# A change to a kernel

A Trainium2 kernel in raw Bass. Each change is traced through the code before it is run; then its result is given, and at the end why.

## The inputs

From the reference program:

~~~python
kernel_name = 'mk_macaron_d1_jaxref_r4_767e16'
_drawn_inputs = setup_inputs
def setup_inputs(seed: int=0):
    np.random.seed(seed)
    _w = jnp.asarray
    def _L0_attn_setup():
        import jax, jax.numpy as jnp
        import numpy as np
        EMBED = 256
        HEADS = 16
        key = jax.random.key(seed)
        ks = jax.random.split(key, 6)
        N, S = (1, 1024)
        half = EMBED // 2
        x = jax.random.normal(ks[0], (N, S, EMBED), dtype=jnp.float32)
        Wq = jax.random.normal(ks[1], (half, half), dtype=jnp.float32) * 0.02
        Wk = jax.random.normal(ks[2], (half, half), dtype=jnp.float32) * 0.02
        Wv = jax.random.normal(ks[3], (half, half), dtype=jnp.float32) * 0.02
        Wo = jax.random.normal(ks[4], (EMBED, half), dtype=jnp.float32) * 0.02
        bo = jnp.zeros((EMBED,), dtype=jnp.float32)
        return {'x': x, 'Wq': Wq, 'Wk': Wk, 'Wv': Wv, 'Wo': Wo, 'bo': bo}
    _L0_attn_in = _L0_attn_setup()
    def _L0_ffn_setup():
        import jax, jax.numpy as jnp
        import numpy as np
        B, N, D = (4, 512, 256)
        SPARSITY = 0.01
        key = jax.random.key(seed)
        k1, k2, k3 = jax.random.split(key, 3)
        x = jax.random.normal(k1, (B, N, D), dtype=jnp.float32)
        spatial = jax.random.normal(k2, (D, D), dtype=jnp.float32) * 0.02
        freq = jnp.fft.fft(spatial, axis=-1)
        k = int(D * SPARSITY)
        mag = jnp.abs(freq)
        kth = jax.lax.top_k(mag, k)[0][:, -1:]
        w_sparse = jnp.where(mag >= kth, freq, 0.0 + 0j)
        bias = jax.random.normal(k3, (D,), dtype=jnp.float32) * 0.01
        return {'x': x, 'w_freq_real': jnp.real(w_sparse).astype(jnp.float32), 'w_freq_imag': jnp.imag(w_sparse).astype(jnp.float32), 'bias': bias}
    _L0_ffn_in = _L0_ffn_setup()
    _d = {'L0_attn_x': _L0_attn_in['x'], 'L0_attn_Wq': _L0_attn_in['Wq'], 'L0_attn_Wk': _L0_attn_in['Wk'], 'L0_attn_Wv': _L0_attn_in['Wv'], 'L0_attn_Wo': _L0_attn_in['Wo'], 'L0_attn_bo': _L0_attn_in['bo'], 'L0_ffn_w_freq_real': _L0_ffn_in['w_freq_real'], 'L0_ffn_w_freq_imag': _L0_ffn_in['w_freq_imag'], 'L0_ffn_bias': _L0_ffn_in['bias']}
    _x0 = _d['L0_attn_x']
    _d['L0_attn_x'] = jax.random.normal(jax.random.fold_in(jax.random.key(seed), 1), (8, 512, 256), dtype=_x0.dtype)
    del _x0
    return _d
def setup_inputs(seed=0):
    import zlib
    import numpy as np
    out = dict(_drawn_inputs(seed))
    spreads = {'L0_attn_bo': (0.0, 0.1)}
    factors = {'L0_attn_Wq': 8.0,
     'L0_attn_Wk': 8.0,
     'L0_attn_Wv': 8.0,
     'L0_attn_Wo': 8.0,
     'L0_ffn_bias': 6.884}
    for name, (base, spread) in spreads.items():
        noise = np.random.default_rng([zlib.crc32(name.encode()), seed]).standard_normal(out[name].shape)
        drawn = base * np.exp(spread * noise) if base else spread * noise
        out[name] = jnp.asarray(drawn.astype(out[name].dtype))
    for name, factor in factors.items():
        out[name] = (out[name] * factor).astype(out[name].dtype)
    return out
~~~

## The kernel

This version passes the check below.

~~~python
import concourse.bass as bass
from concourse import mybir
from contextlib import ExitStack
F32 = mybir.dt.float32
BF16 = mybir.dt.bfloat16
I32 = mybir.dt.int32
ALU = mybir.AluOpType
ACT = mybir.ActivationFunctionType
AX = mybir.AxisListType
B, S, E = 8, 512, 256
H, Dh = 16, 8
HD = H * Dh
P = 128
T = S // P
C = E // P
PARTS = 3
TERMS = PARTS * PARTS
SROW = TERMS * Dh
ROWS = SROW + PARTS
EPS = 1e-5
SCORE_SCALE = 1.0 / float(E // H) ** 0.5
SAFE_SCORE = 60.0
SAFE_PRODUCT = (SAFE_SCORE / SCORE_SCALE) ** 2 / 1.05
NORM_POWER = -0.5
QUADS = 16
PAIRS = 2 * QUADS
PRING = 4
HALF = E // 2 + 1
COL = 32
DEN = 2 * Dh
PREFIX = {0: ["T1_0", "T1_1"], 1: ["F1_0", "F1_1"], 2: ["F1_2", "F1_3"], 4: ["LT"], 5: ["KT"], 6: ["QT"],
          7: ["V"], 8: ["N"], 9: ["NT"]}
SUFFIX = {3: ["WO_0"], 4: ["WO_1"], 5: ["WO_2"], 6: ["WO_3"], 10: ["T3_0"], 11: ["T3_1"],
          12: ["F2_0"], 13: ["F2_1"], 14: ["F2_2"], 15: ["F2_3"]}
GUARD_SLOT = 10
NORM0_SLOT = 11
NPRE = sum(len(v) for v in PREFIX.values())
NSUF = sum(len(v) for v in SUFFIX.values())
FIRST = [(0, "T1_0", 0), (0, "T1_1", 0), (1, "F1_0", 0), (1, "F1_1", 0), (1, "F1_2", 0), (1, "F1_3", 0),
         (2, "LT", 0), (3, "KT", 0), (3, "QT", 0), (3, "N", 0), (3, "V", 0), (3, "NT", 0),
         (4, "T1_0", 1), (4, "T1_1", 1), (4, "F1_0", 1), (4, "F1_1", 1), (4, "F1_2", 1), (4, "F1_3", 1)]
PREFIX_0 = {0: ["LT"], 2: ["KT"], 4: ["QT"], 6: ["V"], 8: ["N"], 9: ["NT"]}
SUFFIX_LAST = {1: ["WO_0"], 2: ["WO_1"], 3: ["WO_2"], 4: ["WO_3"], 6: ["T3_0"], 7: ["T3_1"],
               8: ["F2_0"], 9: ["F2_1"], 10: ["F2_2"], 12: ["F2_3"]}
LAST = [(0, name, B - 1) for name in ("WO_0", "WO_1", "WO_2", "WO_3")] + \
       [(1, name, B - 1) for name in ("T3_0", "T3_1", "F2_0", "F2_1", "F2_2", "F2_3")]
PROLOGUE, EPILOGUE = -1, B
def static(v):
    return isinstance(v, int)
def ring_base(it):
    if static(it) and it <= 0:
        return 0 if it == PROLOGUE else len(FIRST)
    if static(it) and it == EPILOGUE:
        return ring_base(B - 1) + NSUF
    return it * (NPRE + NSUF) + (NPRE - NSUF)
def jobs_of(it):
    if static(it) and it in (PROLOGUE, EPILOGUE):
        return FIRST if it == PROLOGUE else LAST
    pre, suf = PREFIX, SUFFIX
    if static(it) and it == 0:
        pre, suf = PREFIX_0, {}
    if static(it) and it == B - 1:
        pre, suf = {}, SUFFIX_LAST
    return [job for s in range(QUADS)
            for job in [(s, name, it - 1) for name in suf.get(s, [])] + [(s, name, it + 1) for name in pre.get(s, [])]]
def evac_count(name, b, it):
    if static(b) and (name, b) in [job[1:] for job in FIRST]:
        it = PROLOGUE
    jobs = [job[1:] if static(it) else job[1] for job in jobs_of(it)]
    return ring_base(it) + jobs.index((name, b) if static(it) else name) + 1
def quad_units(s):
    g, par, kt = s // 8, (s % 8) // 4, s % 4
    return g, par, kt, [8 * g + 2 * j + par for j in range(4)]
def build_macaron(nc, x, wq_t, wk_t, wv_t, wo_rows, bo, w_re, w_im, bias, cos_tab, sin_tab, ident_in,
                  head_ones_in, out):
    x_v = x.rearrange("b (p t) e -> b p (t e)", t=T)
    out_v = out.rearrange("b (p t) e -> b p (t e)", t=T)
    q_scr = nc.dram_tensor("q_scr", [HD, PARTS, S], BF16, kind="Internal").ap()
    k_scr = nc.dram_tensor("k_scr", [HD, PARTS, PARTS, S], BF16, kind="Internal").ap()
    ctx = ExitStack()
    with ctx:
        def sb(name, shape, dt=F32):
            return ctx.enter_context(nc.sbuf_tensor(name, shape, dt))
        def sem(name):
            return ctx.enter_context(nc.semaphore(name))
        ident = sb("ident", [P, P])
        head_ones = sb("head_ones", [P, 32], BF16)
        cos_sb = sb("cos_sb", [P, C, HALF])
        sin_sb = sb("sin_sb", [P, C, HALF])
        wre_sb = sb("wre_sb", [P, C, E])
        wim_sb = sb("wim_sb", [P, C, E])
        are_t = sb("are_t", [P, C, E])
        aim_t = sb("aim_t", [P, C, E])
        even = [sb(f"even{i}", [P, C, HALF]) for i in range(3)]
        odd = sb("odd", [P, C, HALF])
        half_ffn = sb("half_ffn", [P, C, E])
        wq_sb = sb("wq_sb", [P, HD])
        wk_sb = sb("wk_sb", [P, HD])
        wv_sb = sb("wv_sb", [P, HD])
        wo_sb = sb("wo_sb", [P, E])
        bo_sb = sb("bo_sb", [P, E])
        bias_raw = sb("bias_raw", [P, E])
        waking = sb("waking", [P, S], BF16)
        half_bias = sb("half_bias", [P, E])
        power = sb("power", [P, T])
        x_in = [sb(f"x_in{i}", [P, T, E]) for i in range(2)]
        x1 = [sb(f"x1_{i}", [P, T, E]) for i in range(2)]
        x2 = sb("x2", [P, T, E])
        x_out = sb("x_out", [P, T, E])
        xh = sb("xh", [P, T, E])
        lh = sb("lh", [P, T, HD])
        stats = [sb(f"stats{i}", [P, T, 6]) for i in range(3)]
        mv = [sb(f"mv{i}", [P, T, 2]) for i in range(3)]
        veps = [sb(f"veps{i}", [P, T]) for i in range(3)]
        rstd = [sb(f"rstd{i}", [P, T]) for i in range(3)]
        xT = sb("xT", [P, T, C, P])
        leftT = sb("leftT", [P, S])
        qp = sb("qp", [P, PARTS, S], BF16)
        kp = sb("kp", [P, PARTS, S], BF16)
        rest = sb("rest", [P, S])
        sq_q = sb("sq_q", [P, S], BF16)
        sq_k = sb("sq_k", [P, S], BF16)
        QS = [sb(f"QS{i}", [P, H, S], BF16) for i in range(2)]
        KS = [sb(f"KS{i}", [P, H, S], BF16) for i in range(2)]
        VS = [sb(f"VS{i}", [P, T, H, COL]) for i in range(2)]
        probs = [sb(f"probs{i}", [P, 2, S]) for i in range(PRING)]
        ot_t = sb("ot_t", [P, S // 32, 32])
        recip = sb("recip", [P, S // 32, 2])
        on = sb("on", [P, S // 32, 32])
        otn = sb("otn", [P, S])
        norms = sb("norms", [64, 1])
        norm_row = sb("norm_row", [1, 64])
        norm_prod = sb("norm_prod", [1, H])
        worst = sb("worst", [1, 1])
        safe = sb("safe", [1, 1], I32)
        neg_max = sb("neg_max", [P, T, H])
        shift = sb("shift", [H, PARTS, S], BF16)
        shift_rest = sb("shift_rest", [H, S])
        ones_row = sb("ones_row", [H, S], BF16)
        scores = [ctx.enter_context(nc.psum_tensor(f"scores{i}", [P, 2, S], F32)) for i in range(2)]
        ot = [ctx.enter_context(nc.psum_tensor(f"ot{i}", [P, S], F32)) for i in range(2)]
        misc = [ctx.enter_context(nc.psum_tensor(f"misc{i}", [P, S], F32)) for i in range(2)]
        re_loaded = sem("re_loaded")
        im_loaded = sem("im_loaded")
        ident_loaded = sem("ident_loaded")
        small_loaded = sem("small_loaded")
        x_loaded = [sem(f"x_loaded{i}") for i in range(2)]
        ones_set = sem("ones_set")
        ks_ones = sem("ks_ones")
        consts_set = sem("consts_set")
        bias_set = sem("bias_set")
        ffn_mm = sem("ffn_mm")
        ffn_copied = sem("ffn_copied")
        ffn_summed = sem("ffn_summed")
        misc_ready = sem("misc_ready")
        evacuated = sem("evacuated")
        stats_done = [sem(f"stats_done{i}") for i in range(3)]
        mv_done = [sem(f"mv_done{i}") for i in range(3)]
        veps_done = [sem(f"veps_done{i}") for i in range(3)]
        rstd_done = [sem(f"rstd_done{i}") for i in range(3)]
        normed = [sem(f"normed{i}") for i in range(3)]
        xb_done = sem("xb_done")
        x2b_done = sem("x2b_done")
        qp_step = sem("qp_step")
        kp_step = sem("kp_step")
        sq_done = sem("sq_done")
        x2_begun = sem("x2_begun")
        q_stored = [sem(f"q_stored{g}") for g in range(2)]
        k_stored = [sem(f"k_stored{g}") for g in range(2)]
        rows_loaded = [sem(f"rows_loaded{g}") for g in range(2)]
        guard_step = sem("guard_step")
        shift_zeroed = sem("shift_zeroed")
        waking_set = sem("waking_set")
        max_ready = sem("max_ready")
        max_used = sem("max_used")
        maxT_ready = sem("maxT_ready")
        shift_step = sem("shift_step")
        shift_ready = sem("shift_ready")
        shift_loaded = sem("shift_loaded")
        scores_ready = sem("scores_ready")
        exp_done = sem("exp_done")
        quad_done = sem("quad_done")
        ot_taken = sem("ot_taken")
        ot_step = sem("ot_step")
        otn_ready = sem("otn_ready")
        out_stored = sem("out_stored")
        block = ctx.enter_context(nc.Block())
        def wait(eng, s, value):
            if static(value) and value <= 0:
                return
            eng.wait_ge(s, value)
        def wait_alone(eng, s, value):
            if not static(value):
                value = eng.to_reg(value)
                eng.wait_ge(ones_set, 1)
            wait(eng, s, value)
        def iterations(eng, body):
            body(0, 0)
            with eng.Fori(1, B - 1, 2) as i:
                body(i, 1)
                body(i + 1, 0)
            body(B - 1, 1)
        def half_bank(bank):
            return bank[:, 0:C * HALF].rearrange("p (c e) -> p c e", c=C)
        def bank_of(n, base):
            return misc[(n + (base if static(base) else 0)) % 2]
        def is_first(it):
            return static(it) and it == 0
        def is_last(it):
            return static(it) and it == B - 1
        @block.sync
        def _(sp):
            def load_x(b, par):
                sp.dma_start(x_in[par][:, :, :].rearrange("p t e -> p (t e)"), x_v[b]).then_inc(x_loaded[par], 16)
            def stack_parts(b, par, it):
                halves = [(g, slice(64 * g, 64 * (g + 1)), slice(8 * g, 8 * (g + 1))) for g in range(2)]
                for g, half, heads in halves:
                    wait_alone(sp, kp_step, 3 * (b + 1))
                    wait_alone(sp, rows_loaded[g], 64 * b)
                    sp.dma_start(k_scr[half].rearrange("r i j s -> r i (j s)"),
                                 kp[half, :, :].rearrange("r j s -> r (j s)").unsqueeze(1)
                                 .to_broadcast([64, PARTS, PARTS * S])).then_inc(k_stored[g], 16)
                    wait_alone(sp, qp_step, 3 * (b + 1))
                    sp.dma_start(q_scr[half], qp[half, :, :]).then_inc(q_stored[g], 16)
                    wait_alone(sp, quad_done, QUADS * (b - 1))
                    wait_alone(sp, k_stored[g], 16 * (b + 1))
                    sp.dma_start(KS[par][0:SROW, heads, :],
                                 k_scr[half].rearrange("(h d) i j s -> (d i j) h s", d=Dh)).then_inc(rows_loaded[g], 16)
                    wait_alone(sp, q_stored[g], 16 * (b + 1))
                    for j in range(PARTS):
                        sp.dma_start(QS[par][j:SROW:PARTS, heads, :],
                                     q_scr[half].rearrange("(h d) i s -> (d i) h s", d=Dh)).then_inc(rows_loaded[g], 16)
            def shift_rows(b, par):
                wait_alone(sp, shift_ready, b + 1)
                for j in range(PARTS):
                    sp.dma_start(QS[par][SROW + j:SROW + j + 1, :, :], shift[:, j, :]).then_inc(shift_loaded, 16)
            def store_out(b, it):
                for i in range(2):
                    wait_alone(sp, evacuated, evac_count(f"F2_{2 * i + 1}", b, it))
                    sp.dma_start(out_v[b][:, 2 * i * E:2 * (i + 1) * E],
                                 x_out[:, 2 * i:2 * i + 2, :].rearrange("p t e -> p (t e)")).then_inc(out_stored, 16)
            def store_last_out(b):
                for t in range(T):
                    sp.wait_ge(evacuated, evac_count(f"F2_{t}", b, EPILOGUE))
                    sp.dma_start(out_v[b][:, t * E:(t + 1) * E], x_out[:, t, :]).then_inc(out_stored, 16)
            sp.sem_inc(out_stored, 32)
            sp.dma_start(wre_sb[:, :, :], w_re.rearrange("(c p) e -> p c e", p=P)).then_inc(re_loaded, 16)
            sp.dma_start(wim_sb[:, :, :], w_im.rearrange("(c p) e -> p c e", p=P)).then_inc(im_loaded, 16)
            load_x(0, 0)
            sp.dma_start(bias_raw[:, :], bias.partition_broadcast(P)).then_inc(small_loaded, 16)
            sp.dma_start(bo_sb[:, :], bo.partition_broadcast(P)).then_inc(small_loaded, 16)
            sp.dma_start(wo_sb[:, :], wo_rows).then_inc(small_loaded, 16)
            load_x(1, 1)
            sp.wait_ge(ones_set, 1)
            for i in range(2):
                for j in range(PARTS):
                    sp.dma_start(KS[i][SROW + j:SROW + j + 1, :, :], ones_row[:, :]).then_inc(ks_ones, 16)
            stack_parts(0, 0, PROLOGUE)
            def body(it, par):
                if not (static(it) and it + 2 >= B):
                    wait_alone(sp, evacuated, ring_base(it))
                    load_x(it + 2, par)
                if not is_last(it):
                    stack_parts(it + 1, 1 - par, it)
                    shift_rows(it + 1, 1 - par)
                if not is_first(it):
                    store_out(it - 1, it)
            body(0, 0)
            with sp.Fori(1, B - 3, 2) as i:
                body(i, 1)
                body(i + 1, 0)
            for it in range(B - 3, B):
                body(it, it % 2)
            store_last_out(B - 1)
            sp.wait_ge(out_stored, 32 * B + 16 * T)
        @block.gpsimd
        def _(pool):
            nc.gpsimd.memset(ones_row[:, :], 1.0).then_inc(ones_set, 1)
            nc.gpsimd.memset(power[:, :], NORM_POWER).then_inc(consts_set, 1)
            for i in range(2):
                nc.gpsimd.memset(VS[i][:, :, :, :], 0.0).then_inc(consts_set, 1)
            pool.wait_ge(consts_set, 3)
            for i in range(2):
                for par in range(2):
                    nc.gpsimd.memset(VS[i][:, :, par::2, DEN + Dh * par:DEN + Dh * (par + 1)], 1.0).then_inc(consts_set, 1)
            def rstd_of(k, count, tiles=slice(0, T)):
                wait_alone(pool, mv_done[k], count)
                nc.gpsimd.tensor_scalar(veps[k][:, tiles], mv[k][:, tiles, 1], EPS, None, ALU.add).then_inc(veps_done[k], 1)
                wait(pool, veps_done[k], count)
                nc.gpsimd.tensor_tensor(rstd[k][:, tiles], veps[k][:, tiles], power[:, tiles], ALU.pow).then_inc(rstd_done[k], 1)
            def add_bias(buf, done, k, count, tiles=slice(0, T)):
                wait(pool, normed[k], count)
                nc.gpsimd.tensor_tensor(buf[:, tiles, :], buf[:, tiles, :],
                                        half_bias[:, :].unsqueeze(1).to_broadcast([P, tiles.stop - tiles.start, E]),
                                        ALU.add).then_inc(done, 1)
            def square(parts, sq, step, b):
                wait(pool, step, 3 * b + 1)
                nc.gpsimd.tensor_tensor(sq[:, :], parts[:, 0, :], parts[:, 0, :], ALU.mult).then_inc(sq_done, 1)
            rstd_of(0, 1)
            pool.wait_ge(small_loaded, 16 * 7)
            nc.gpsimd.tensor_scalar(half_bias[:, :], bias_raw[:, :], 0.5, None, ALU.mult).then_inc(bias_set, 1)
            pool.wait_ge(bias_set, 1)
            add_bias(x_in[0], xb_done, 0, 1)
            rstd_of(1, 1)
            rstd_of(0, 2)
            square(kp, sq_k, kp_step, 0)
            square(qp, sq_q, qp_step, 0)
            add_bias(x_in[1], xb_done, 0, 2)
            rstd_of(1, 2)
            def body(it, par, tail=True):
                if not is_first(it) and not is_last(it):
                    rstd_of(1, it + 2)
                if not is_last(it):
                    square(kp, sq_k, kp_step, it + 1)
                if not is_first(it):
                    rstd_of(2, it)
                if not is_last(it):
                    square(qp, sq_q, qp_step, it + 1)
                if not is_first(it):
                    add_bias(x2, x2b_done, 2, it)
                if tail:
                    rstd_of(0, it + 3)
                    add_bias(x_in[par], xb_done, 0, it + 3)
            body(0, 0)
            with pool.Fori(1, B - 3, 2) as i:
                body(i, 1)
                body(i + 1, 0)
            for it in range(B - 3, B):
                body(it, it % 2, tail=it + 2 < B)
            for i in range(2):
                rstd_of(2, B + i, slice(2 * i, 2 * i + 2))
            for i in range(2):
                add_bias(x2, x2b_done, 2, B + i, slice(2 * i, 2 * i + 2))
        @block.scalar
        def _(act):
            act.dma_start(cos_sb[:, :, :], cos_tab.rearrange("(c p) e -> p c e", p=P)).then_inc(re_loaded, 16)
            act.dma_start(sin_sb[:, :, :], sin_tab.rearrange("(c p) e -> p c e", p=P)).then_inc(im_loaded, 16)
            act.dma_start(ident[:, :], ident_in).then_inc(ident_loaded, 16)
            act.dma_start(head_ones[:, :], head_ones_in).then_inc(small_loaded, 16)
            act.dma_start(wq_sb[:, :], wq_t).then_inc(small_loaded, 16)
            act.dma_start(wk_sb[:, :], wk_t).then_inc(small_loaded, 16)
            act.dma_start(wv_sb[:, :], wv_t).then_inc(small_loaded, 16)
            for piece, bank, copy in ((1, scores[0][:, 0], even[0]), (3, scores[1][:, 0], even[1])):
                act.wait_ge(ffn_mm, piece)
                nc.scalar.copy(copy[:, :, :], half_bank(bank)).then_inc(ffn_copied, 1)
            for piece, bank, copy in ((5, scores[0][:, 0], even[2]), (6, scores[0][:, 1], odd)):
                act.wait_ge(ffn_mm, piece)
                nc.scalar.mul(copy[:, :, :], half_bank(bank), 0.5 / E).then_inc(ffn_copied, 1)
            act.wait_ge(shift_ready, 1)
            for j in range(PARTS):
                act.dma_start(QS[0][SROW + j:SROW + j + 1, :, :], shift[:, j, :]).then_inc(shift_loaded, 16)
            def body(b, par):
                for u in range(PAIRS):
                    wait(act, scores_ready, PAIRS * b + u + 1)
                    wait(act, quad_done, QUADS * b + (u - PRING) // 2 + 1)
                    nc.scalar.activation(probs[u % PRING][:, :, :], scores[u % 2][:, :, :], ACT.Exp,
                                         scale=SCORE_SCALE).then_inc(exp_done, 1)
            iterations(act, body)
        @block.tensor
        def _(pe):
            mm = nc.tensor.matmul
            def spectral(bank, lhsT, rhs):
                for m in range(C):
                    for c in range(C):
                        last = mm(bank[:, m * HALF:(m + 1) * HALF], lhsT[:, c, m * P:(m + 1) * P], rhs[:, c, :],
                                  start=c == 0, stop=c == C - 1)
                last.then_inc(ffn_mm, 1)
            def keep_awake(n, bank=ot[1][:, :]):
                for _ in range(n):
                    mm(bank, waking[:, 0:P], waking[:, :], start=True, stop=True)
            pe.wait_ge(waking_set, 1)
            keep_awake(8)
            pe.wait_ge(re_loaded, 32)
            spectral(scores[0][:, 0], wre_sb, cos_sb)
            pe.wait_ge(im_loaded, 32)
            spectral(scores[0][:, 1], wim_sb, sin_sb)
            spectral(scores[1][:, 0], wim_sb, cos_sb)
            spectral(scores[1][:, 1], wre_sb, sin_sb)
            def job(name, n, base, b, it):
                bank = bank_of(n, base)
                def after(done):
                    (wait_alone if name == "NT" else wait)(pe, evacuated, evac_count(done, b, it))
                (wait_alone if name in ("N", "NT") else wait)(pe, evacuated, base + n - 1)
                kind, i = name[:2], int(name[-1]) if "_" in name else 0
                if kind in ("T1", "T3"):
                    wait(pe, normed[0 if kind == "T1" else 2], b + 1 + (i if static(it) and it == EPILOGUE else 0))
                    for t in range(2):
                        for c in range(C):
                            last = nc.tensor.transpose(bank[:, (C * t + c) * P:(C * t + c + 1) * P],
                                                       xh[:, 2 * i + t, c * P:(c + 1) * P], ident[:, :])
                elif kind in ("F1", "F2"):
                    after(("T1" if kind == "F1" else "T3") + f"_{i // 2}")
                    for c in range(C):
                        last = mm(bank[:, 0:E], xT[:, i, c, :], half_ffn[:, c, :], start=c == 0, stop=c == C - 1)
                elif kind == "WO":
                    wait(pe, otn_ready, b + 1)
                    last = mm(bank[:, 0:E], otn[:, i * P:(i + 1) * P], wo_sb[:, :], start=True, stop=True)
                elif name == "LT":
                    wait(pe, normed[1], b + 1)
                    for t in range(T):
                        last = nc.tensor.transpose(bank[:, t * P:(t + 1) * P], lh[:, t, :], ident[:, :])
                elif name in ("QT", "KT"):
                    after("LT")
                    last = mm(bank[:, :], (wq_sb if name == "QT" else wk_sb)[:, :], leftT[:, :], start=True, stop=True)
                elif name == "V":
                    for t in range(T):
                        last = mm(bank[:, t * HD:(t + 1) * HD], leftT[:, t * P:(t + 1) * P], wv_sb[:, :],
                                  start=True, stop=True)
                elif name == "N":
                    wait_alone(pe, sq_done, 2 * (b + 1))
                    mm(bank[0:32, :], head_ones[:, :], sq_q[:, :], start=True, stop=True)
                    last = mm(bank[32:64, :], head_ones[:, :], sq_k[:, :], start=True, stop=True)
                elif name == "NT":
                    after("N")
                    last = mm(bank[0:1, 0:64], norms[:, :], ident[0:64, 0:64], start=True, stop=True)
                last.then_inc(misc_ready, 1)
            def score_pair(b, par, u):
                g, _, kt, heads = quad_units(u // 2)
                if u in (0, PAIRS // 2):
                    rows_ready(b, g)
                wait(pe, exp_done, PAIRS * b + u - 1)
                for i in range(2):
                    h = heads[2 * (u % 2) + i]
                    last = mm(scores[u % 2][:, i, :], KS[par][0:ROWS, h, kt * P:(kt + 1) * P],
                              QS[par][0:ROWS, h, :], start=True, stop=True)
                last.then_inc(scores_ready, 1)
            def rows_ready(b, g):
                wait(pe, rows_loaded[g], 64 * (b + 1))
                if g == 0:
                    wait(pe, shift_loaded, 48 * (b + 1))
            def value_quad(b, par, s):
                g, p, kt, heads = quad_units(s)
                if s == 0:
                    wait(pe, evacuated, evac_count("V", 0, PROLOGUE) if is_first(b) else ring_base(b))
                if s % 8 == 0:
                    wait(pe, ot_taken, 2 * b + g - 1)
                wait(pe, exp_done, PAIRS * b + 2 * s + 2)
                for j, h in enumerate(heads):
                    last = mm(ot[g][COL * j:COL * (j + 1), :], VS[par][:, kt, h, :],
                              probs[(2 * s + j // 2) % PRING][:, j % 2, :], start=s % 8 == 0, stop=s % 8 == 7)
                last.then_inc(quad_done, 1)
            def maxima(b, par, base):
                wait_alone(pe, guard_step, 3 * (b + 1))
                small = pe.value_load(safe[0:1, 0:1], min_val=0, max_val=1)
                with pe.If(small == 0):
                    wait(pe, evacuated, base)
                    wait(pe, rows_loaded[0], 64 * (b + 1))
                    wait(pe, rows_loaded[1], 64 * (b + 1))
                    for h in range(H):
                        for t in range(T):
                            n = h * T + t
                            if n >= 2:
                                wait(pe, max_used, H * T * b + n - 1)
                            mm(misc[n % 2][:, :], QS[par][0:SROW, h, t * P:(t + 1) * P], KS[par][0:SROW, h, :],
                               start=True, stop=True).then_inc(max_ready, 1)
                    wait(pe, max_used, H * T * (b + 1))
                    for t in range(T):
                        last = mm(misc[0][0:H, t * P:(t + 1) * P], neg_max[:, t, :], ident[:, :], start=True, stop=True)
                    last.then_inc(maxT_ready, 1)
                    wait(pe, shift_step, 3 * b + 2)
                with pe.Else():
                    pe.sem_inc(max_ready, H * T)
                    pe.sem_inc(maxT_ready, 1)
            def run_jobs(it, s, between={}):
                for n, (at, name, b) in enumerate(jobs_of(it)):
                    if at == s:
                        keep_awake(between.get(name, 0))
                        job(name, n, ring_base(it), b, it)
            pe.wait_ge(ffn_summed, 2)
            spectral(scores[0][:, 0], are_t, cos_sb)
            pe.wait_ge(ffn_summed, 4)
            spectral(scores[0][:, 1], aim_t, sin_sb)
            pe.wait_ge(ident_loaded, 16)
            run_jobs(PROLOGUE, 0)
            pe.wait_ge(ffn_summed, 6)
            pe.wait_ge(small_loaded, 16 * 7)
            pe.wait_ge(consts_set, 7)
            run_jobs(PROLOGUE, 1)
            keep_awake(18)
            run_jobs(PROLOGUE, 2)
            run_jobs(PROLOGUE, 3, between={"N": 7})
            keep_awake(8)
            maxima(0, 0, evac_count("NT", 0, PROLOGUE))
            run_jobs(PROLOGUE, 4)
            keep_awake(4)
            pe.wait_ge(ks_ones, 96)
            score_pair(0, 0, 0)
            score_pair(0, 0, 1)
            def body(it, par):
                for s in range(QUADS):
                    for u in (2 * s + 2, 2 * s + 3):
                        if u < PAIRS:
                            score_pair(it, par, u)
                    if s == QUADS - 1 and not is_last(it):
                        score_pair(it + 1, 1 - par, 0)
                        score_pair(it + 1, 1 - par, 1)
                    value_quad(it, par, s)
                    if s == GUARD_SLOT + 1 and not is_last(it):
                        maxima(it + 1, 1 - par, ring_base(it) + len([1 for job in jobs_of(it) if job[0] <= GUARD_SLOT]))
                    run_jobs(it, s)
            iterations(pe, body)
            keep_awake(8, scores[0][:, 0, :])
            run_jobs(EPILOGUE, 0)
            keep_awake(12, scores[0][:, 0, :])
            run_jobs(EPILOGUE, 1)
        @block.vector
        def _(dve):
            def got(n, base):
                wait(dve, misc_ready, base + n + 1)
            def norm_stats(k, src, t, last):
                ins = nc.vector.bn_stats(stats[k][:, t, :], src[:, t, :])
                if last:
                    ins.then_inc(stats_done[k], 1)
            def norm_moments(k, count, tiles=range(T)):
                wait_alone(dve, stats_done[k], count)
                for t in tiles:
                    last = nc.vector.bn_aggr(mv[k][:, t, :], stats[k][:, t, :])
                last.then_inc(mv_done[k], 1)
            def norm_apply(k, src, dst, width, count, tiles=range(T)):
                wait(dve, rstd_done[k], count)
                for t in tiles:
                    last = nc.vector.tensor_scalar(dst[:, t, 0:width], src[:, t, 0:width], mv[k][:, t, 0:1],
                                                   rstd[k][:, t:t + 1], ALU.subtract, ALU.mult)
                last.then_inc(normed[k], 1)
            def norm0_moments(b, par):
                wait(dve, x_loaded[par], 8 * (b - par) + 16)
                for t in range(T):
                    norm_stats(0, x_in[par], t, t == T - 1)
                norm_moments(0, b + 1)
            def norm0(b, par):
                norm0_moments(b, par)
                norm_apply(0, x_in[par], xh, E, b + 1)
            def split(bank, parts, step, b, count):
                wait(dve, rows_loaded[0], 64 * b)
                wait(dve, rows_loaded[1], 64 * b)
                nc.vector.tensor_copy(parts[:, 0, :], bank[:, :]).then_inc(step, 1)
                wait(dve, step, 3 * b + 1)
                nc.vector.tensor_tensor(rest[:, :], bank[:, :], parts[:, 0, :], ALU.subtract).then_inc(evacuated, 1)
                wait(dve, evacuated, count)
                nc.vector.tensor_copy(parts[:, 1, :], rest[:, :]).then_inc(step, 1)
                wait(dve, step, 3 * b + 2)
                nc.vector.tensor_tensor(parts[:, 2, :], rest[:, :], parts[:, 1, :], ALU.subtract).then_inc(step, 1)
            def evacuate(name, n, base, b, par, it):
                bank = bank_of(n, base)
                got(n, base)
                kind, i = name[:2], int(name[-1]) if "_" in name else 0
                tile = bank[:, 0:E]
                if kind in ("T1", "T3"):
                    nc.vector.tensor_copy(xT[:, 2 * i:2 * i + 2, :, :],
                                          bank[:, :].rearrange("p (t c q) -> p t c q", t=2, c=C)).then_inc(evacuated, 1)
                elif kind == "F1":
                    wait(dve, xb_done, b + 1)
                    wait(dve, x2_begun, b - 1)
                    nc.vector.tensor_tensor(x1[par][:, i, :], tile, x_in[par][:, i, :], ALU.add).then_inc(evacuated, 1)
                elif kind == "WO":
                    wait(dve, x2_begun, b + 1)
                    nc.vector.tensor_tensor(x2[:, i, :], tile, x2[:, i, :], ALU.add).then_inc(evacuated, 1)
                elif kind == "F2":
                    wait(dve, x2b_done, b + 1 + (i // 2 if static(it) and it == EPILOGUE else 0))
                    wait(dve, out_stored, 32 * (b + 1))
                    nc.vector.tensor_tensor(x_out[:, i, :], tile, x2[:, i, :], ALU.add).then_inc(evacuated, 1)
                elif name == "LT":
                    nc.vector.tensor_copy(leftT[:, :], bank[:, :]).then_inc(evacuated, 1)
                    if not (static(b) and b == 0):
                        wait(dve, shift_loaded, 48 * b)
                        nc.vector.memset(shift[:, :, :].bitcast(I32), 0).then_inc(shift_zeroed, 1)
                elif name == "QT":
                    split(bank, qp, qp_step, b, base + n + 1)
                elif name == "KT":
                    wait(dve, sq_done, 2 * b)
                    split(bank, kp, kp_step, b, base + n + 1)
                elif name == "V":
                    if not (static(b) and b < 2):
                        wait(dve, quad_done, QUADS * (b - 1))
                    for r in range(2):
                        last = nc.vector.tensor_copy(
                            VS[par][:, :, r::2, Dh * r:Dh * (r + 1)],
                            bank[:, :].rearrange("p (t h r d) -> p t h r d", t=T, r=2, d=Dh)[:, :, :, r, :])
                    last.then_inc(evacuated, 1)
                elif name == "N":
                    nc.vector.reduce_max(norms[:, :], bank[0:64, :], AX.X).then_inc(evacuated, 1)
                elif name == "NT":
                    nc.vector.tensor_copy(norm_row[:, :], bank[0:1, 0:64]).then_inc(evacuated, 1)
                    wait(dve, evacuated, base + n + 1)
                    nc.vector.tensor_tensor(norm_prod[:, :], norm_row[:, 0:H], norm_row[:, 32:32 + H], ALU.mult).then_inc(guard_step, 1)
                    wait(dve, guard_step, 3 * b + 1)
                    nc.vector.reduce_max(worst[:, :], norm_prod[:, :], AX.X).then_inc(guard_step, 1)
                    wait(dve, guard_step, 3 * b + 2)
                    nc.vector.tensor_scalar(safe[:, :], worst[:, :], SAFE_PRODUCT, None, ALU.is_le).then_inc(guard_step, 1)
            def normalize(b, g):
                wait(dve, quad_done, QUADS * b + 8 * (g + 1))
                nc.vector.transpose(ot_t[:, :, :].rearrange("p c r -> p (c r)"), ot[g][:, :]).then_inc(ot_taken, 1)
                wait(dve, ot_taken, 2 * b + g + 1)
                nc.vector.reciprocal(recip[:, :, :], ot_t[:, :, DEN::Dh]).then_inc(ot_step, 1)
                wait(dve, ot_step, 4 * b + 2 * g + 1)
                wait(dve, otn_ready, b)
                nc.vector.tensor_tensor(on[:, :, DEN * g:DEN * (g + 1)].rearrange("p c (r d) -> p c r d", d=Dh),
                                        ot_t[:, :, 0:DEN].rearrange("p c (r d) -> p c r d", d=Dh),
                                        recip[:, :, :].unsqueeze(3).to_broadcast([P, S // 32, 2, Dh]),
                                        ALU.mult).then_inc(ot_step, 1)
                if g == 1:
                    wait(dve, ot_step, 4 * b + 4)
                    nc.vector.transpose(otn[:, :], on[:, :, :].rearrange("p c r -> p (c r)")).then_inc(otn_ready, 1)
            def begin_x2(par):
                nc.vector.tensor_tensor(x2[:, :, :], x1[par][:, :, :], bo_sb[:, :].unsqueeze(1).to_broadcast([P, T, E]),
                                        ALU.add).then_inc(x2_begun, 1)
            def guard(b):
                wait_alone(dve, guard_step, 3 * (b + 1))
                wait_alone(dve, shift_zeroed, b + 1)
                small = dve.value_load(safe[0:1, 0:1], min_val=0, max_val=1)
                with dve.If(small == 0):
                    for n in range(H * T):
                        wait(dve, max_ready, H * T * b + n + 1)
                        nc.vector.tensor_reduce(neg_max[:, n % T, n // T:n // T + 1], misc[n % 2][:, :], AX.X, ALU.max,
                                                negate=True).then_inc(max_used, 1)
                    wait(dve, maxT_ready, b + 1)
                    bank = misc[0][0:H, :]
                    nc.vector.tensor_copy(shift[:, 0, :], bank).then_inc(shift_step, 1)
                    wait(dve, shift_step, 3 * b + 1)
                    nc.vector.tensor_tensor(shift_rest[:, :], bank, shift[:, 0, :], ALU.subtract).then_inc(shift_step, 1)
                    wait(dve, shift_step, 3 * b + 2)
                    nc.vector.tensor_copy(shift[:, 1, :], shift_rest[:, :]).then_inc(shift_step, 1)
                    wait(dve, shift_step, 3 * b + 3)
                    nc.vector.tensor_tensor(shift[:, 2, :], shift_rest[:, :], shift[:, 1, :], ALU.subtract).then_inc(shift_ready, 1)
                with dve.Else():
                    dve.sem_inc(shift_step, 3)
                    dve.sem_inc(max_used, H * T)
                    dve.sem_inc(shift_ready, 1)
            def run_jobs(it, par, s):
                for n, (at, name, b) in enumerate(jobs_of(it)):
                    if at != s:
                        continue
                    jpar = b % 2 if static(b) else 1 - par
                    evacuate(name, n, ring_base(it), b, jpar, it)
                    kind = name[:2]
                    if kind not in ("F1", "WO") or (static(it) and it == EPILOGUE):
                        continue
                    k, src = (1, x1[jpar]) if kind == "F1" else (2, x2)
                    i = int(name[-1])
                    for t in ([i - 1] if i else []) + ([i] if i == T - 1 else []):
                        wait(dve, evacuated, evac_count(f"{kind}_{t}", b, it))
                        norm_stats(k, src, t, t == T - 1)
                    if i == T - 1:
                        norm_moments(k, b + 1)
                        if kind == "F1" and not (static(it) and it == PROLOGUE):
                            norm_apply(1, src, lh, HD, b + 1)
            def last_suffix():
                b, jobs, base = B - 1, [job[1] for job in LAST], ring_base(EPILOGUE)
                def take(name):
                    evacuate(name, jobs.index(name), base, b, b % 2, EPILOGUE)
                for i in range(2):
                    tiles = range(2 * i, 2 * i + 2)
                    for t in tiles:
                        take(f"WO_{t}")
                    for t in tiles:
                        wait(dve, evacuated, evac_count(f"WO_{t}", b, EPILOGUE))
                        norm_stats(2, x2, t, t == tiles[-1])
                    norm_moments(2, b + 1 + i, tiles)
                for i in range(2):
                    norm_apply(2, x2, xh, E, b + 1 + i, range(2 * i, 2 * i + 2))
                for name in jobs[T:]:
                    take(name)
            def fold(dst, cosines, sines, low, high, pieces, copies):
                dve.wait_ge(ffn_mm, pieces)
                dve.wait_ge(ffn_copied, copies)
                nc.vector.tensor_tensor(dst[:, :, 0:HALF], cosines[:, :, :], sines, low).then_inc(ffn_summed, 1)
                nc.vector.tensor_tensor(dst[:, :, HALF:E], cosines[:, :, HALF - 2:0:-1], sines[:, :, HALF - 2:0:-1],
                                        high).then_inc(ffn_summed, 1)
            nc.vector.memset(waking[:, :].bitcast(I32), 0).then_inc(waking_set, 1)
            nc.vector.memset(shift[:, :, :].bitcast(I32), 0).then_inc(shift_zeroed, 1)
            dve.wait_ge(consts_set, 7)
            norm0_moments(0, 0)
            fold(are_t, even[0], half_bank(scores[0][:, 1]), ALU.add, ALU.subtract, 2, 1)
            fold(aim_t, even[1], half_bank(scores[1][:, 1]), ALU.subtract, ALU.add, 4, 2)
            norm_apply(0, x_in[0], xh, E, 1)
            fold(half_ffn, even[2], odd[:, :, :], ALU.subtract, ALU.add, 6, 4)
            run_jobs(PROLOGUE, 0, 0)
            run_jobs(PROLOGUE, 0, 1)
            norm0_moments(1, 1)
            norm_apply(1, x1[0], lh, HD, 1)
            run_jobs(PROLOGUE, 0, 2)
            norm_apply(0, x_in[1], xh, E, 2)
            run_jobs(PROLOGUE, 0, 3)
            guard(0)
            run_jobs(PROLOGUE, 0, 4)
            norm_apply(1, x1[1], lh, HD, 2)
            def body(it, par, tail=True):
                for s in range(QUADS):
                    if s == 0 and not is_first(it):
                        normalize(it - 1, 1)
                    run_jobs(it, par, s)
                    if s == (5 if is_last(it) else 7) and not is_first(it):
                        norm_apply(2, x2, xh, E, it)
                    if s == 9:
                        normalize(it, 0)
                    if s == 0 and not is_first(it):
                        begin_x2(1 - par)
                    if s == GUARD_SLOT and not is_last(it):
                        guard(it + 1)
                    if s == NORM0_SLOT and tail:
                        norm0(it + 2, par)
            body(0, 0)
            with dve.Fori(1, B - 3, 2) as i:
                body(i, 1)
                body(i + 1, 0)
            for it in range(B - 3, B):
                body(it, it % 2, tail=it + 2 < B)
            dve.wait_ge(evacuated, ring_base(EPILOGUE))
            begin_x2((B - 1) % 2)
            normalize(B - 1, 1)
            last_suffix()
def kernel(L0_attn_x, L0_attn_Wq, L0_attn_Wk, L0_attn_Wv, L0_attn_Wo, L0_attn_bo,
           L0_ffn_w_freq_real, L0_ffn_w_freq_imag, L0_ffn_bias):
    import numpy as np
    import concourse.bacc as bacc
    from concourse.bass_utils import run_bass_kernel_spmd
    wo_rows = np.zeros((P, E), np.float32)
    wo = np.asarray(L0_attn_Wo)
    for h in range(H):
        g, j, par = h // 8, (h % 8) // 2, h % 2
        r = COL * j + DEN * g + Dh * par
        wo_rows[r:r + Dh, :] = wo[:, h * Dh:(h + 1) * Dh].T
    angle = 2.0 * np.pi * (np.outer(np.arange(E), np.arange(HALF)) % E) / E
    head_ones = np.zeros((P, 32), np.float32)
    head_ones[np.arange(P), np.arange(P) // Dh] = 1.0
    import ml_dtypes
    arrays = {
        "x": np.ascontiguousarray(L0_attn_x),
        "wq_t": np.ascontiguousarray(np.asarray(L0_attn_Wq).T),
        "wk_t": np.ascontiguousarray(np.asarray(L0_attn_Wk).T),
        "wv_t": np.ascontiguousarray(np.asarray(L0_attn_Wv).T),
        "wo_rows": wo_rows,
        "bo": np.ascontiguousarray(L0_attn_bo),
        "w_re": np.ascontiguousarray(L0_ffn_w_freq_real),
        "w_im": np.ascontiguousarray(L0_ffn_w_freq_imag),
        "bias": np.ascontiguousarray(L0_ffn_bias),
        "cos_tab": np.cos(angle).astype(np.float32),
        "sin_tab": np.sin(angle).astype(np.float32),
        "ident_in": np.eye(P, dtype=np.float32),
        "head_ones_in": head_ones.astype(ml_dtypes.bfloat16),
    }
    nc = bacc.Bacc("TRN2", target_bir_lowering=False, num_devices=1)
    args = [nc.dram_tensor(n, a.shape, mybir.dt.from_np(a.dtype), kind="ExternalInput").ap()
            for n, a in arrays.items()]
    out = nc.dram_tensor("out", (B, S, E), F32, kind="ExternalOutput").ap()
    build_macaron(nc, *args, out)
    r = run_bass_kernel_spmd(nc, [arrays], core_ids=[0])
    return r.results[0]["out"]
~~~

## The check

Each version is built for the chip and then run in the instruction-level simulator with its race detector on. The run must end, and the outputs must be finite and agree with the reference within bounds. A version can fail by a data race, a semaphore race, a deadlock, NaN or inf, wrong values, a read of memory that it has not written, or a refusal by the build. The simulator fills memory that was never written with NaN and refuses most reads of bytes that still belong to an earlier tile.

## Change 1, to the kernel above

~~~diff
--- before.py
+++ after.py
@@ -356,6 +356,12 @@
                     nc.scalar.activation(probs[u % PRING][:, :, :], scores[u % 2][:, :, :], ACT.Exp,
                                          scale=SCORE_SCALE).then_inc(exp_done, 1)
             iterations(act, body)
+            for i in range(2):
+                n = evac_count(f"T3_{i}", B - 1, EPILOGUE)
+                act.wait_ge(misc_ready, n)
+                act.wait_ge(evacuated, n - 1)
+                nc.scalar.copy(xT[:, 2 * i:2 * i + 2, :, :],
+                               bank_of(n - 1, 0)[:, :].rearrange("p (t c q) -> p t c q", t=2, c=C)).then_inc(evacuated, 1)
         @block.tensor
         def _(pe):
             mm = nc.tensor.matmul
@@ -658,7 +664,7 @@
                     norm_moments(2, b + 1 + i, tiles)
                 for i in range(2):
                     norm_apply(2, x2, xh, E, b + 1 + i, range(2 * i, 2 * i + 2))
-                for name in jobs[T:]:
+                for name in jobs[T + 2:]:
                     take(name)
             def fold(dst, cosines, sines, low, high, pieces, copies):
                 dve.wait_ge(ffn_mm, pieces)
~~~

### Trace

1. Hunk by hunk.
 - Hunk 1 (scalar): after `iterations(act, body)`, two copies from `misc` banks into `xT`. They wait on `misc_ready` and `evacuated`, and each adds 1 to `evacuated`.
 - Hunk 2 (vector, `last_suffix`): `jobs[T:]` becomes `jobs[T + 2:]`, so DVE no longer takes T3_0 and T3_1. It takes only F2_0 to F2_3.

2. Numbers. `NPRE` = 12 and `NSUF` = 10, so `ring_base(7)` = 7*22+2 = 156 and `ring_base(EPILOGUE)` = 166. `LAST` indexes are WO_0..3 = 0..3, T3_0 = 4, T3_1 = 5, F2_0..3 = 6..9. `evac_count` gives T3_0 = 171, T3_1 = 172, F2_0 = 173, F2_1 = 174.

3. Do the new copies name the right banks? ACT uses `bank_of(n - 1, 0)`: 170 % 2 = 0 and 171 % 2 = 1. PE writes T3_0 through `bank_of(4, 166)` = misc[0] and T3_1 through misc[1]. The `act.wait_ge(misc_ready, n)` values 171 and 172 equal base + n + 1 in `got`. Banks and producer waits agree.

4. Is the operand legal? ScalarE reads PSUM fp32 and writes SBUF fp32. The source is [P, 2, 2, 128] from 512 columns, and `xT[:, 2*i:2*i+2]` has the same shape. The removed DVE copy used this same view, and each lane keeps its partition.

5. Could ACT overwrite `xT` under an older reader? The earlier readers are the F2 matmuls of batch 6 in iteration 7. Their results were evacuated by DVE before count 166, and ACT first waits for 170. That wait also puts WO_3's evacuation of misc[1] (169 % 2) before ACT's first copy, so the WO side closes.

6. Do the waits create a cycle? PE T3_0 waits for 169 and T3_1 for 170; DVE supplies both with WO_2 and WO_3. `normed[2]` reaches 8 and 9 from `norm_apply`, ahead of the F2 takes. ACT supplies 171 and F2_0 starts. All ten epilogue increments still exist in total (4 DVE, 2 ACT, 4 DVE), ending at 176. No cycle appears.

7. Is the count on `evacuated` still one ordered chain? Before the change DVE performed every increment, so 172 meant T3_1 was copied. Now:
 - ACT: T3_0 copy adds 1, making 171; T3_1 copy waits `misc_ready` 172 and `evacuated` 171, then adds 1.
 - PE: F2_0 (n = 6) waits `base + n - 1` = 171 and `after("T3_0")` = 171, then writes misc[0] and raises `misc_ready` to 173.
 - DVE: take(F2_0) waits `misc_ready` 173, `x2b_done` 8 and `out_stored` 256, then adds 1 to `evacuated`.
 None of these DVE waits refers to ACT's T3_1 copy. Once 171 stands, the ACT copy of T3_1 and the chain PE F2_0 then DVE F2_0 run side by side. Either can supply the step 171 to 172.

8. Who waits on 172? PE F2_1 (n = 7) executes `wait(pe, evacuated, base + n - 1)` = 172, then writes `misc[173 % 2]` = misc[1], the bank ACT reads for T3_1. If DVE's F2_0 increment supplies 172, PE writes the bank during or before the ACT read. F2_2 waits `after("T3_1")` = 172 and base + 7 = 173. With F2_0 and F2_1 from DVE plus T3_0, 173 is reachable without T3_1, so `xT[:, 2]` could be stale as well.

9. Does anything else order ACT's T3_1 before DVE's F2_0? `x2b_done` comes from gpsimd on `normed[2]`, and `out_stored` comes from earlier stores; neither depends on ACT. PE queue order places T3_1's transposes before F2_0, but that orders the writer and not ACT's read. The Trainium skill's overview says engines run in parallel and synchronize only through semaphores. The gap stays open.

10. Does timing favour a harmless run? ACT's T3_1 copy of 512 elements follows its T3_0 copy closely, while F2_0 needs two fp32 matmuls and a DVE add. ACT probably increments first, so values might come out right. The missing order remains: a wait for 172 has two unordered candidate increments.

11. Other users are the store waits, `evac_count("F2_t")` = 173 to 176. They mix the same increments; 173 can stand for F2_0 only if T3_1 has also counted. The final 176 is sound.

12. Weighing: the semaphore fault on `evacuated` at 172 is present on every schedule as unordered increments. The PSUM conflict on misc[1] needs DVE to overtake ACT and follows from it. No deadlock, illegal operand or unwritten read was found. The forecast is a semaphore race reported on `evacuated`, with a data race as the weaker alternative.

Verdict before the run: it fails with a semaphore race (chance of passing: 5 in 100).

### Result

The version failed with a semaphore race.

~~~text
SemaphoreRace: DVE (I-5802) increments semaphore 114:evacuated from 172 to 173 and is not ordered after PE (I-3467)'s wait for it >= 172, which can be met by Activation (I-1145) (incremented it to 172) and also by this update: on hardware the wait may pass after either.
~~~

## Trying a fix

Steps 7 and 8 found it: DVE I-5802 is F2_0's increment, Activation I-1145 is the T3_1 copy's, and PE I-3467 is likely F2_1's wait for 172. DVE must wait for 172 before taking F2_0, which orders every later increment.

~~~diff
--- before.py
+++ after.py
@@ -665,4 +665,5 @@
                 for i in range(2):
                     norm_apply(2, x2, xh, E, b + 1 + i, range(2 * i, 2 * i + 2))
+                dve.wait_ge(evacuated, evac_count("T3_1", b, EPILOGUE))
                 for name in jobs[T + 2:]:
                     take(name)
~~~

DVE's four F2 increments now follow ACT's 171 and 172, so 172 implies that T3_1 was copied, and 173 to 176 keep their meaning. PE's T3_1 transposes need only 170 and normed[2] at 9, both supplied by DVE before the new wait, so no cycle forms. Earlier counts come from DVE alone, and ACT starts after 170. A second fault hidden behind the first remains a small risk. Chance of passing: 94 in 100.

The patched version passed the check.

The run confirms that the wait for 172 closes the race and causes no deadlock; the patched version was not run on a chip. It cures the fault: DVE's F2 increments now follow both T3 copies. It gives up only the overlap of ACT's T3_1 copy with DVE's F2_0 evacuation, and both copies stay on ACT. The printed lines show no other place to mend.

## Why change 1 failed

The message reports an increment that could also meet a wait and is not ordered after it. Such an increment is safe when it is ordered after that wait, or after the increments that the wait counts; F2_0's was ordered after neither. Before the change DVE made every increment of `evacuated` in program order, so each count named one job.

A chip could be harmed (not run): if DVE goes first, F2_1 may write misc[1] while ACT reads it, which the Trainium skill's PSUM page calls a collision, and F2_2 may read `xT` before T3_1 is copied.

The trace in hindsight. The forecast before the first run was right. Steps 7 and 8 decided it, and the message confirms the semaphore and both updates.

Step 11 is false where it says "173 can stand for F2_0 only if T3_1 has also counted". From 170, T3_0, F2_0 and F2_1 also make 173, as step 8 had counted. ACT adds at most two, so 173 to 176 always include F2_0 to F2_3 in turn.

The misc[1] conflict and stale `xT` of step 8 are absent from the patched version. How often DVE would overtake ACT, step 10's timing guess, stays unsettled.

To carry over. When a job in a chain counted by one semaphore moves to another engine, check for each later wait whether its value can also be reached by an increment that is ordered neither after the wait nor after the increments that it counts, such as the next job's increment from the old engine; equal totals do not show that a count still names one job.
